# A change to a kernel

A Trainium2 kernel in raw Bass. Each change is traced through the code before it is run; then its result is given, and at the end why.

## The inputs

From the reference program:

~~~python
kernel_name = 'mk_adaln_d2_jaxref_r8_daa2c0'
~~~

The reference program's inputs, by name, type and shape:

~~~text
L0_attn_hidden_states: float32 [8, 512, 256]
L0_attn_w_qkv: float32 [256, 384]
L0_attn_k_pos: float32 [8, 16, 8]
L0_attn_v_pos: float32 [8, 16, 8]
L0_attn_k_cw1: float32 [128, 128]
L0_attn_k_cb1: float32 [128]
L0_attn_k_cw2: float32 [128, 8]
L0_attn_k_cb2: float32 [8]
L0_attn_v_cw1: float32 [128, 128]
L0_attn_v_cb1: float32 [128]
L0_attn_v_cw2: float32 [128, 8]
L0_attn_v_cb2: float32 [8]
L0_attn_mem_ck: float32 [8, 1, 8]
L0_attn_mem_cv: float32 [8, 1, 8]
L0_attn_w_gate: float32 [256, 96]
L0_attn_b_gate: float32 [96]
L0_attn_w_out: float32 [256, 256]
L0_ffn_gate_weight: float32 [32, 128, 256]
L0_ffn_up_weight: float32 [32, 128, 256]
L0_ffn_down_weight: float32 [32, 256, 128]
L0_ffn_topk_idx: int32 [2048, 4]
L0_ffn_topk_weight: float32 [2048, 4]
L0_c: float32 [8, 256]
L0_wmod: float32 [256, 1536]
L1_attn_c_attn_w: float32 [256, 768]
L1_attn_c_attn_b: float32 [768]
L1_attn_c_proj_w: float32 [256, 256]
L1_attn_c_proj_b: float32 [256]
L1_attn_cam_gate: float32 [128]
L1_attn_cam_w0: float32 [1]
L1_attn_cam_w1: float32 [1]
L1_ffn_ln_w: float32 [256]
L1_ffn_ff_ln_w: float32 [256]
L1_ffn_wq: float32 [256, 2048]
L1_ffn_wk: float32 [256, 512]
L1_ffn_wv: float32 [256, 512]
L1_ffn_wo: float32 [2048, 256]
L1_ffn_wg: float32 [256, 16]
L1_ffn_w1: float32 [16, 256, 256]
L1_ffn_w3: float32 [16, 256, 256]
L1_ffn_w2: float32 [16, 256, 256]
L1_c: float32 [8, 256]
L1_wmod: float32 [256, 1536]
~~~

## The kernel

This version passes the check below. Parts that the changes do not touch are left out, as marked.

~~~python
import math
from contextlib import ExitStack
import numpy as np
import concourse.bass as bass
from concourse import mybir
F32 = mybir.dt.float32
BF16 = mybir.dt.bfloat16
U32 = mybir.dt.uint32
I32 = mybir.dt.int32
ALU = mybir.AluOpType
ACT = mybir.ActivationFunctionType
AX = mybir.AxisListType.X
# ... lines 13 to 20 left out
        self.sem, self.n, self.total, self.values = sem, 0, 0, {}
    def tick(self, by=1):
        self.n += by
        return by
    def mark(self, step, by=1):
        self.n += by
        self.values[step] = self.n
        return by
    def at(self, step):
        return self.values[step] if step in self.values else 1
# ... lines 31 to 35 left out
    def take(self, signal, step):
        i = self.k % len(self.banks)
        self.k += 1
        old, self.held[i] = self.held[i], (signal, step)
        self.bank[step] = self.banks[i]
        return self.banks[i], old
    def of(self, step):
        return self.bank[step]
# ... lines 44 to 46 left out
    def wait_ge(self, sem, value):
        return self
    def then_inc(self, sem, by):
        return self
# ... lines 51 to 58 left out
def vacate(e, old):
    if old:
        e.wait_ge(old[0].sem, old[0].at(old[1]))
# ... lines 62 to 136 left out
def program(nc, D, out):
    with ExitStack() as top:
        def sem(n):
            return top.enter_context(nc.semaphore(n))
        def sig(n):
            return Signal(sem(n))
        def sbt(ctx, n, shape, dt=F32):
            return ctx.enter_context(nc.sbuf_tensor(n, shape, dt))
        engines = (nc.tensor, nc.vector, nc.scalar, nc.gpsimd, nc.sync)
        PS = top.enter_context(nc.psum_tensor("PS", [128, 8, 512], F32))
        ident = sbt(top, "ident", [128, 128])
        ones = sbt(top, "ones", [128, 128])
        mb2 = sbt(top, "mb", [128, 2, 3, 256])
# ... lines 150 to 153 left out
        xout = out.rearrange("b (i p) d -> p (b i) d", p=128)
# ... lines 155 to 169 left out
        def load_mod(e, sig_, slot, step, layer, half, b):
            e.dma_start(mb2[:, slot, :, :].rearrange("p c d -> p (c d)"),
                        D["modr"][b:b + 1, layer, 768 * half:768 * half + 768].to_broadcast([128, 768])
                        ).then_inc(sig_.sem, sig_.mark(step, 16))
# ... lines 174 to 176 left out
        def dve_moments(e, dve, b, X):
            for i in range(4):
                chain(e, dve)
                e.bn_stats(st6[:, i, :], X(4 * b + i)).then_inc(dve.sem, dve.tick())
                chain(e, dve)
                e.bn_aggr(mv[:, i, :], st6[:, i, :]).then_inc(dve.sem, dve.tick())
            chain(e, dve)
            e.tensor_scalar(rs[:, 0, :], mv[:, :, 1], EPS, None, ALU.add).then_inc(dve.sem, dve.mark(("var", b)))
        def dve_normalise(e, act, dve, b, X, dst, mb, rows=(0, 1, 2, 3)):
            if 0 in rows:
                e.wait_ge(act.sem, act.at(("root", b)))
# ... lines 188 to 194 left out
                                       ).then_inc(dve.sem, dve.mark(("norm", b)))
        def act_root(e, act, dve, b, kind="root", var="var"):
# ... lines 197 to 207 left out
            e.wait_ge(act.sem, act.at((name + "root", b)))
# ... lines 209 to 235 left out
        def phase_a(ctx, slots, owner):
            def sb(n, shape, dt=F32):
                return sbt(ctx, "a_" + n, shape, dt)
            wq = sb("wq", [128, 2, 704])
# ... lines 240 to 268 left out
            Xa = sb("X", [128, 12, 256])
            h = sb("h", [128, 4, 256])
            hT = sb("hT", [128, 2, 512])
# ... lines 272 to 297 left out
            acc = sb("acc", [128, 2, 4, 256])
# ... lines 299 to 305 left out
            to = sb("to", [128, 128])
            oT = sb("oT", [128, 2, 128])
            tmp = sb("tmp", [128, 256])
            c_b, c_b2 = sig("a_rows"), sig("a_rowmod")
            pe, dve, act, c_in = sig("a_tensor"), sig("a_vector"), sig("a_scalar"), sig("a_inputs")
            c_s, c_kv, c_kr, c_out = sig("a_split"), sig("a_kv"), sig("a_kr"), sig("a_out")
            c_t, c_l, c_p, pool_ = sig("a_tokens"), sig("a_lists"), sig("a_project"), sig("a_pool")
            c_c, c_id, c_ch, c_z, c_m = sig("a_cond"), sig("a_ident"), sig("a_choices"), sig("a_zeros"), sig("a_modr")
            c_w = [sig(f"a_wmod{i}") for i in range(2)]
# ... lines 315 to 317 left out
            hot = acc[:, 1, :, :].rearrange("p i d -> p (i d)").bitcast(BF16).rearrange("p (c e) -> p c e", c=64)
# ... lines 319 to 329 left out
            onesb = small[:, 1104:1168].bitcast(BF16)
# ... lines 331 to 336 stand in the diff
            c_max = [sig(f"a_max{i}") for i in range(2)]
# ... lines 338 to 340 left out
            def X(g):
# ... lines 342 to 354 left out
            def chained(n):
                _, b, i, hf, kind, _, _, _ = quads[n]
# ... lines 357 to 372 left out
            def steps(prepare, compressed, probe, shift, moved, score, times, fold, turn, project, close, after):
# ... lines 374 to 390 left out
                for s in range(quads[-1][0] + 5):
# ... lines 392 to 404 left out
                        first += 1
# ... lines 406 to 412 stand in the diff
                    order = [(k / parts, side.piece) for k in range(parts)]
# ... lines 414 to 429 left out
            def idle(*a):
                return iter(())
            def sync(e):
                def load_x(b):
                    if b >= 3:
                        e.wait_ge(c_out.sem, c_out.at(("x", b - 3)))
                    e.dma_start(Xa[:, 4 * (b % 3):4 * (b % 3) + 4, :], xin[:, 4 * b:4 * b + 4, :]
# ... lines 437 to 443 stand in the diff
                    yield
                    yield
                    e.wait_ge(c_kv.sem, c_kv.at(("kv", b)))
# ... lines 447 to 465 left out
                    for j, s in enumerate((0, 1, 0, 2, 0, 1)):
                        for z in range(2):
                            e.dma_start(K6[8 * j:8 * j + 8, y, z, :, :],
                                        D["scr"][s, 0:64, 2, :].rearrange("(c d) t -> d c t", d=8)
                                        ).then_inc(c_k6[y].sem, c_k6[y].mark(("k6", b), 16))
                    for _ in range(6):
# ... lines 472 to 477 stand in the diff
                        e.wait_ge(c_m.sem, c_m.at(("md", 1)))
                    e.wait_ge(c_s.sem, c_s.at(("s", b)))
# ... lines 480 to 493 left out
                def moved(b, i):
                    e.wait_ge(act.sem, act.at(("shT", b, i)))
                    for kind in range(2):
                        for s in range(3):
                            row = (80, 96)[kind] + s
                            e.dma_start(Q6[row:row + 1, :, 128 * i:128 * i + 128],
                                        shT[32 * s:32 * s + 32, i % 2, kind, :]
                                        ).then_inc(c_max[i % 2].sem, c_max[i % 2].mark(("max", 4 * b + i), 16))
                def close(b):
                    e.wait_ge(dve.sem, dve.at(("x", b, 3)))
# ... lines 504 to 510 stand in the diff
                    if k == 0:
                        e.wait_ge(dve.sem, dve.at(("norm", b + 2)))
                        e.dma_start(mb2[:, b % 2, 0:2, :].rearrange("p c d -> p (c d)"),
                                    D["modr"][b:b + 1, 0, 768:1280].to_broadcast([128, 512])
                                    ).then_inc(c_b2.sem, c_b2.mark(("rows", b), 16))
                    elif k == 7:
                        e.wait_ge(dve.sem, dve.at(("norm", 8 + b)))
                        e.dma_start(D["brow"][512 * b:512 * b + 512, :].rearrange("(i p) d -> p i d", p=128),
                                    Xa[:, 4 * (b % 3):4 * (b % 3) + 4, :]).then_inc(c_b.sem, c_b.mark(("rows", b), 16))
                    elif k == 8 and b < 4:
                        e.wait_ge(c_b.sem, c_b.at(("rows", b)))
# ... lines 522 to 528 left out
                    e.dma_start(t[:], D[n]).then_inc(c_p.sem, c_p.mark("project", 16))
# ... lines 530 to 541 left out
                                ).then_inc(c_in.sem, c_in.mark("all", 16))
# ... lines 543 to 550 left out
            def tensor(e):
                def prepare(b):
                    def project(c0, n, free, step):
                        p, old = RM.take(*free)
                        vacate(e, old)
# ... lines 556 to 563 stand in the diff
                    e.wait_ge(dve.sem, dve.at(("hT", b, 0)))
                    e.wait_ge(act.sem, act.at(("hT", b, 1)))
                    if b == 0:
                        e.wait_ge(c_p.sem, c_p.at("project"))
# ... lines 568 to 585 left out
                        e.wait_ge(c_in.sem, c_in.at("all"))
# ... lines 587 to 701 left out
                                     start=False, stop=True).then_inc(pe.sem, pe.mark(("top", b, u, kind, gs[0])))
# ... lines 703 to 711 left out
                             ).then_inc(pe.sem, pe.mark(("top", b, u, kind, gs[0])))
# ... lines 713 to 774 left out
                    e.wait_ge(dve.sem, dve.at(("acc", 4 * (4 * b + i) + 3)))
# ... lines 776 to 778 left out
                def project(b, i):
                    p, old = RP.take(dve, ("y", b, i))
                    vacate(e, old)
                    e.wait_ge(act.sem, act.at(("oT", b, i)))
                    for k in range(2):
                        e.matmul(p[:, 0:256], oT[:, k, :], wo[:, k, :], start=(k == 0), stop=(k == 1)
                                 ).then_inc(pe.sem, pe.mark(("y", b, i)))
# ... lines 786 to 814 left out
                e.wait_ge(c_id.sem, c_id.at("ident"))
                steps(prepare, compressed, probe, idle, moved, score, times, fold, turn, project, idle, idle)
# ... lines 817 to 825 stand in the diff
                    yield
# ... lines 827 to 847 left out
                        e.wait_ge(c_in.sem, c_in.at("all"))
# ... lines 849 to 919 left out
                            ).then_inc(c_ch.sem, c_ch.mark("all", 16))
# ... lines 921 to 929 left out
            def vector(e):
# ... lines 931 to 941 left out
                def split3_bits(dst, src, rest, step):
# ... lines 943 to 950 left out
                    e.tensor_tensor(rest, rest, dst[1], ALU.subtract).then_inc(dve.sem, dve.tick())
# ... lines 952 to 970 stand in the diff
                        dve_normalise(e, act, dve, b, X, h, mb, (k,))
                        if k < 3:
# ... lines 973 to 979 stand in the diff
                        starts()
# ... lines 981 to 986 left out
                        e.wait_ge(c_p.sem, c_p.at("project"))
# ... lines 988 to 1023 left out
                        e.wait_ge(c_in.sem, c_in.at("all"))
# ... lines 1025 to 1059 left out
                def compressed(b, i):
# ... lines 1061 to 1067 left out
                    e.tensor_reduce(z4[:, 0, :], cs[:], AX, ALU.max).then_inc(dve.sem, dve.mark(("top", b, i)))
# ... lines 1069 to 1124 left out
                    e.tensor_tensor(ac.rearrange("p (a d) -> p a d", d=8), ac.rearrange("p (a d) -> p a d", d=8),
# ... lines 1126 to 1131 stand in the diff
                    n = (96 if i else 128) if kind else 128 * i + 128
                    c = 4 * hh + gs[0]
                    e.wait_ge(pe.sem, pe.at(("top", b, u, kind, gs[0])))
# ... lines 1135 to 1137 left out
                                    ).then_inc(dve.sem, dve.mark(("top", b, u, kind, gs[0])))
# ... lines 1139 to 1143 left out
                def fold(n):
                    _, b, i, hf, kind, _, _, _ = quads[n]
# ... lines 1146 to 1159 left out
                    e.tensor_tensor(av, av, tv, ALU.add).then_inc(dve.sem, dve.mark(("acc", c)))
                def after(b, k):
# ... lines 1162 to 1176 left out
                    elif 3 <= k < 7:
                        if k == 3:
                            e.wait_ge(c_out.sem, c_out.at(("x", b)))
                            e.wait_ge(c_b2.sem, c_b2.at(("rows", b)))
# ... lines 1181 to 1186 stand in the diff
                def choices():
                    e.wait_ge(c_ch.sem, c_ch.at("all"))
# ... lines 1189 to 1192 left out
                                    ).then_inc(dve.sem, dve.mark("hot"))
# ... lines 1194 to 1293 left out
            def pool(e):
                e.memset(v9[:], 1.0).then_inc(pool_.sem, pool_.tick())
                chain(e, pool_)
                e.memset(qsp[64:128, :, 2, :], 0.0).then_inc(pool_.sem, pool_.mark("zero"))
                e.dma_start(tok[:], D["tok"]).then_inc(c_t.sem, c_t.mark("tok", 16))
# ... lines 1299 to 1305 stand in the diff
                    yield
                    e.wait_ge(dve.sem, dve.at(("top", b, i)))
# ... lines 1308 to 1315 left out
                def times(n):
                    if n == 0:
                        e.wait_ge(dve.sem, dve.at("slots"))
                    if n % 3 == 0 and n < 192:
                        c = n // 3
                        e.wait_ge(act.sem, act.at(("exp", 3 * c, 3)))
                        e.indirect_dma_start(D["list"], bass.IndirectOffsetOnAxis(slots[:, c:c + 1], 0),
# ... lines 1323 to 1329 stand in the diff
                return sbt(ctx, "bc_" + n, shape, dt)
            T = 48
            lnw, wk, wv, wq, y0, h0, hT0, W = first
            order = (4, 5, 6, 7, 0, 1, 2, 3)
            Xs = sb("X", [128, 32, 256])
# ... lines 1335 to 1338 left out
            ids = sb("ids", [128, T, 2], U32)
# ... lines 1340 to 1350 left out
            mc = sb("mod", [128, 3, 3, 256])
            h = sb("h", [128, 4, 256])
            hT = sb("hT", [128, 2, 512])
# ... lines 1354 to 1380 left out
            def steps(front, main, tile, begin):
                for _ in front(0):
                    pass
                ahead, mains, t = iter(()), [], 0
                for s in range(94):
                    if s % 10 == 0 and s < 80:
                        mains.append(main(s // 10))
                    if s % 10 == 4 and s < 70:
                        ahead = front(s // 10 + 1)
                    if s >= 66:
                        begin(s - 77)
                    next(ahead, None)
                    for pieces in (mains[-3:-1], mains[-1:]):
                        if t < T + 2:
                            tile(t)
                            t += 1
                        for m in pieces:
                            next(m, None)
            def idle(*a):
                return iter(())
            def sync(e):
                def mod(n):
                    e.dma_start(mc[:, n % 3, :, :].rearrange("p c d -> p (c d)"),
                                D["modr"][order[n]:order[n] + 1, 1, 0:768].to_broadcast([128, 768])
                                ).then_inc(c_mc[n % 3].sem, c_mc[n % 3].mark(n, 16))
                def rows(b):
                    e.dma_start(Xs[:, 4 * b:4 * b + 4, :], xout[:, 4 * b:4 * b + 4, :]
                                ).then_inc(c_x[b].sem, c_x[b].mark("x", 16))
# ... lines 1409 to 1424 left out
                def begin(k):
# ... lines 1426 to 1430 left out
                    elif k == -1:
                        for w, n in ((wk, "wk1"), (wq, "wq1"), (wv, "wv1")):
                            e.dma_start(w[:], D[n]).then_inc(c_fw.sem, c_fw.tick(16))
# ... lines 1434 to 1448 stand in the diff
                e.dma_start(ba[:], D["ba1"]).then_inc(c_in.sem, c_in.tick(16))
                e.dma_start(bv[:], D["bv1"].to_broadcast([128, 256])).then_inc(c_in.sem, c_in.tick(16))
                e.dma_start(lw[:, 0:1], D["cw0"]).then_inc(c_in.sem, c_in.tick(16))
                e.dma_start(lw[:, 1:2], D["cw1c"]).then_inc(c_in.sem, c_in.tick(16))
# ... lines 1453 to 1467 stand in the diff
                for t in range(T):
# ... lines 1469 to 1484 left out
                                                 ).then_inc(c_y[b].sem, c_y[b].mark("rows", 16))
# ... lines 1486 to 1489 left out
                        e.wait_ge(c_in.sem, c_in.at("all"))
                    pe_columns(e, pe, dve, act, R, "hT", (dve, ("norm", n)), h, n)
                    yield
                    e.wait_ge(dve.sem, dve.at(("hT", n, 0)))
                    e.wait_ge(act.sem, act.at(("hT", n, 1)))
# ... lines 1495 to 1648 left out
                        e.wait_ge(dve.sem, dve.at(("top", n, kind, i)))
# ... lines 1650 to 1688 left out
                            e.wait_ge(c_w.sem, c_w.at("all"))
                        e.wait_ge(c_x[b].sem, c_x[b].at("x"))
                        e.wait_ge(c_y[b].sem, c_y[b].at("rows"))
# ... lines 1692 to 1720 left out
                        e.wait_ge(pe.sem, pe.at(("hT", n - 1, 1)))
# ... lines 1722 to 1730 left out
                        e.wait_ge(c_in.sem, c_in.at("all"))
# ... lines 1732 to 1805 left out
                                        ).then_inc(dve.sem, dve.mark(("top", n, kind, i)))
# ... lines 1807 to 1844 left out
                            e.wait_ge(act.sem, act.at(("hroot", 99)))
# ... lines 1846 to 1876 left out
        def phase_d(ctx, slots, owner, tally, ti, tt, first):
# ... lines 1878 to 1889 left out
            HT = sb("HT", [128, 2, 512])
# ... lines 1891 to 1900 left out
            lg = sb("lg", [128, 4, 16])
            top = sb("top", [128, 4, 8])
# ... lines 1903 to 1921 left out
            c_in, c_b, c_n, c_x, c_o = sig("d_inputs"), sig("d_table"), sig("d_new"), sig("d_x"), sig("d_out")
            c_mb = [sig(f"d_mod{i}") for i in range(2)]
            c_q = [sig(f"d_q{i}") for i in range(4)]
            c_k = [sig(f"d_k{i}") for i in range(2)]
            c_p = [sig(f"d_pairs{i}") for i in range(2)]
            S = Ring([PS[:, 0:2, :], PS[:, 2:4, :]])
            TX = Ring([PS[:, 4, :], PS[:, 5, :], PS[:, 6, :], PS[:, 7, :]])
# ... lines 1929 to 1942 left out
            projects = []
# ... lines 1944 to 1964 stand in the diff
                for m in sorted(ahead):
# ... lines 1966 to 1979 stand in the diff
                    if n >= 5 and n % 2 and (n - 5) // 2 < 4 * N:
                        turn((n - 5) // 2, 0)
                    if n < 8 * N:
# ... lines 1983 to 1988 stand in the diff
                        if 0 <= b < 8 and n - 64 * (b + 1) in late:
                            after(*late[n - 64 * (b + 1)], b)
                    if n < 7 * N and n % N in ahead:
                        before(*ahead[n % N], n // N + 1)
            def idle(*a):
                return iter(())
            def sync(e):
                def before(piece, k, b):
# ... lines 1997 to 2000 left out
                        e.wait_ge(dve.sem, dve.at(("lg", b - 2)))
# ... lines 2002 to 2013 left out
                def after(piece, k, b):
# ... lines 2015 to 2017 left out
                    elif piece == "x2":
                        if b < 7:
                            e.wait_ge(dve.sem, dve.at(("norm", b + 1)))
# ... lines 2021 to 2023 left out
                        if b == 7:
# ... lines 2025 to 2028 left out
                            e.dma_start(tab, D["tiles"]).then_inc(c_b.sem, c_b.mark("table", 16))
                            e.dma_start(lte, D["lte"]).then_inc(c_b.sem, c_b.mark("table", 16))
# ... lines 2031 to 2038 stand in the diff
                        for s in range(2):
                            if kind == "q":
                                r, sem_ = 64 * (g % 2) + 32 * s, c_q[a % 2 * 2 + c]
# ... lines 2042 to 2052 stand in the diff
                    for k in range(2):
                        p, old = TX.take(act, (name, b, k))
# ... lines 2055 to 2059 left out
                def before(piece, k, b):
                    if piece == "hT" and b:
                        columns("hT", h, ("h", b), b)
                def after(piece, k, b):
# ... lines 2064 to 2068 left out
                        e.wait_ge(act.sem, act.at(("HT", b)))
# ... lines 2070 to 2072 left out
                                         start=(k == 0), stop=(k == 1)).then_inc(pe.sem, pe.mark(("lg", b)))
                    elif piece == "rank":
                        p, old = TX.take(dve, ("rank", b))
                        vacate(e, old)
                        e.wait_ge(dve.sem, dve.at(("hot", b)))
                        e.matmul(p[:, 0:64], below[:], hot[:].rearrange("p i e -> p (i e)"), start=True, stop=False)
                        for i in range(1, 4):
                            for j in range(i):
                                e.matmul(p[:, 16 * i:16 * i + 16], onesb[:], hot[:, j, :], start=False,
                                         stop=(i == 3 and j == 2))
# ... lines 2083 to 2106 stand in the diff
                    p, old = S.take(act, ("exp", n))
# ... lines 2108 to 2113 left out
                    for r in range(2):
                        rows = slice(64 * r, 64 * r + 64)
# ... lines 2116 to 2157 left out
                        e.wait_ge(c_in.sem, c_in.at("all"))
# ... lines 2159 to 2166 left out
            def scalar(e):
                def before(piece, k, b):
# ... lines 2169 to 2176 left out
                            e.wait_ge(pe.sem, pe.at(("hT", b, k)))
                            e.activation(hT2[:, b % 2, k, :], TX.of(("hT", b, k)), ACT.Copy
                                         ).then_inc(act.sem, act.mark(("hT", b, k)))
                        act.mark(("hT", b), 0)
                def after(piece, k, b):
                    if piece == "h2root":
                        act_root(e, act, dve, b, "h2root", "h2var")
                    elif piece == "HT":
                        for k in range(2):
                            e.wait_ge(pe.sem, pe.at(("HT", b, k)))
                            e.activation(HT[:, k, :], TX.of(("HT", b, k)), ACT.Copy
                                         ).then_inc(act.sem, act.mark(("HT", b, k)))
                        act.mark(("HT", b), 0)
# ... lines 2190 to 2201 stand in the diff
                    nk = 128 * i + 128
# ... lines 2203 to 2224 left out
            def vector(e):
                def moments(row, i):
                    chain(e, dve)
                    e.bn_stats(st6[:, i, :], row).then_inc(dve.sem, dve.tick())
                    chain(e, dve)
                    e.bn_aggr(mv[:, i, :], st6[:, i, :]).then_inc(dve.sem, dve.tick())
# ... lines 2231 to 2241 left out
                        e.wait_ge(act.sem, act.at((name + "root", b)))
# ... lines 2243 to 2262 left out
                            e.wait_ge(c_mb[b % 2].sem, c_mb[b % 2].at(("mod", b)))
# ... lines 2264 to 2272 left out
                                e.wait_ge(pe.sem, pe.at(("HT", b - 2)))
# ... lines 2274 to 2283 left out
                            e.wait_ge(pe.sem, pe.at(("hT", b + 1)))
# ... lines 2285 to 2294 left out
                        e.tensor_tensor(xb[:], xb[:], y, ALU.add).then_inc(dve.sem, dve.mark(("xa", b)))
                    elif piece == "lg":
                        e.wait_ge(pe.sem, pe.at(("lg", b)))
                        e.tensor_copy(lg[:].rearrange("p i e -> p (i e)"), TX.of(("lg", b))[:, 0:64]
                                      ).then_inc(dve.sem, dve.mark(("lg", b)))
# ... lines 2300 to 2307 left out
                                        ).then_inc(dve.sem, dve.mark(("ge", b)))
# ... lines 2309 to 2317 left out
                                        ).then_inc(dve.sem, dve.mark(("hot", b)))
                    elif piece == "rank":
                        p = TX.of(("rank", b))
                        e.wait_ge(pe.sem, pe.at(("rank", b)))
# ... lines 2322 to 2326 left out
                                        ).then_inc(dve.sem, dve.mark(("rank", b)))
                    elif piece == "gates":
                        e.wait_ge(act.sem, act.at(("ge", b)))
# ... lines 2330 to 2357 left out
                def table():
# ... lines 2359 to 2386 left out
                    e.tensor_tensor(tt[:, 1, :], tl[:, 0, :], tl[:, 2, :], ALU.subtract).then_inc(dve.sem, dve.tick())
# ... lines 2388 to 2405 stand in the diff
                    nk = 128 * i + 128
                    if n == 0:
                        e.wait_ge(c_in.sem, c_in.at("all"))
# ... lines 2409 to 2430 left out
                def collect(J):
                    b, _, i, _, _ = unit(4 * J)
# ... lines 2433 to 2438 left out
            def pool(e):
                def after(piece, j, b):
                    if piece == "meta":
                        if j == 0:
                            e.wait_ge(dve.sem, dve.at(("pos", b)))
                            e.wait_ge(c_n.sem, c_n.at("new"))
                        for m in (2 * j, 2 * j + 1):
# ... lines 2446 to 2453 stand in the diff
                        kind_, a_, c_ = previous[key]
                        sem_ = c_q[a_ % 2 * 2 + c_] if kind_ == "q" else c_k[c_]
                        e.wait_ge(sem_.sem, sem_.at(previous[key]))
                    e.wait_ge(dve.sem, dve.at(key))
                    e.tensor_tensor(rr[:, 0, :], tr_[:, 0, 0, :], tr_[:, 1, 1, :], ALU.subtract
                                    ).then_inc(pool_.sem, pool_.tick())
                    e.tensor_tensor(rr[:, 1, :], tr_[:, 0, 1, :], tr_[:, 1, 0, :], ALU.add
                                    ).then_inc(pool_.sem, pool_.mark(key))
                def scores(n):
                    if n:
# ... lines 2464 to 2477 stand in the diff
                                    zr[:, n % 7, :].unsqueeze(2).to_broadcast([128, 2, nk]), ALU.mult
                                    ).then_inc(pool_.sem, pool_.mark(("p", n)))
                steps(idle, after, project, scores, idle, idle, idle, idle, idle)
            return ((tensor, vector, scalar, pool, sync),
                    (pe, dve, act, pool_, c_in, c_r, c_wo, c_b, c_n, c_x, c_o, *c_mb, *c_q, *c_k, *c_p), (S, TX))
        def phase_e(ctx, ti, tt, W):
            def sb(n, shape, dt=F32):
                return sbt(ctx, "e_" + n, shape, dt)
            T = 72
            Xs = sb("X", [128, 32, 256])
            place = sb("place", [128, 1])
            kept = sb("kept", [128, 144])
            to = sb("to", [128, 8, 2], U32)
# ... lines 2491 to 2516 left out
                def rows(t):
                    if t >= 4:
                        e.wait_ge(pe.sem, pe.at(("xT", t - 4)))
                        e.wait_ge(dve.sem, dve.at(("gates", t - 4)))
                    for a in range(2):
                        k = 2 * t + a
                        row = e.value_load(ti[0:1, 0, k:k + 1], min_val=0, max_val=17 * 4096 - 128)
                        e.dma_start(xg[:, t % 4, a, :], D["xrow"][bass.ds(row, 128), :]
                                    ).then_inc(c_g[t % 4].sem, c_g[t % 4].mark(("rows", t), 16))
# ... lines 2526 to 2529 left out
                                ).then_inc(c_gb.sem, c_gb.mark("all", 16))
# ... lines 2531 to 2562 left out
                    e.wait_ge(c_g[t % 4].sem, c_g[t % 4].at(("rows", t)))
# ... lines 2564 to 2709 left out
        W = sbt(top, "W", [128, 24576])
# ... lines 2711 to 2782 left out
def kernel(**inputs):
# ... lines 2784 to 2787 left out
    for name, a in layouts({k: np.asarray(v) for k, v in inputs.items()}).items():
        arrays["in_" + name] = a
        aps[name] = nc.dram_tensor("in_" + name, a.shape, mybir.dt.from_np(a.dtype), kind="ExternalInput").ap()
    aps["kvs"] = nc.dram_tensor("kvs", (128, 512), F32, kind="Internal").ap()
    aps["list"] = nc.dram_tensor("list", (96 * 128, 1), U32, kind="Internal").ap()
    aps["brow"] = nc.dram_tensor("brow", (2048, 256), F32, kind="Internal").ap()
    aps["yrow"] = nc.dram_tensor("yrow", (96 * 128, 256), F32, kind="Internal").ap()
    aps["scr"] = nc.dram_tensor("scr", (3, 128, 3, 512), BF16, kind="Internal").ap()
    aps["xrow"] = nc.dram_tensor("xrow", (17 * 4096, 265), F32, kind="Internal").ap()
# ... lines 2797 to 2803 left out
~~~

## The check

Each version is built for the chip and then run in the instruction-level simulator with its race detector on. The run must end, and the outputs must be finite and agree with the reference within bounds. A version can fail by a data race, a semaphore race, a deadlock, NaN or inf, wrong values, a read of memory that it has not written, or a refusal by the build. The simulator fills memory that was never written with NaN and refuses most reads of bytes that still belong to an earlier tile. The race detector takes semaphore waits and drains, with what follows from them, as order. Queue order serves between TensorE's matmuls and transposes, except in the row-tile case below; on another engine it does not order a compute instruction's write after an earlier compute instruction's read, whatever the distance. It also counts as data races, when nothing orders them, two engines on one PSUM bank and 32-partition quadrant, reads included; two matmuls from different row tiles of one tiling mode into one bank and quadrant; and two Pool instructions in which different Q7 cores both read or both write the same 16 partitions, the cores being counted from each operand's start partition. A wait on an engine's compute instruction covers its earlier compute instructions. Most reads of SBUF or PSUM bytes last written under another tensor's name are refused, padding included.

## Change 1, to the kernel above

~~~diff
--- before.py
+++ after.py
@@ -331,6 +331,7 @@
             silu = small[:, 1168:1200].rearrange("p (l k b) -> p l k b", l=2, k=2)
             c_x = [sig(f"a_x{i}") for i in range(3)]
             c_mb = [sig(f"a_mod{i}") for i in range(2)]
+            c_gate = [sig(f"a_gate{i}") for i in range(2)]
             c_k6 = [sig(f"a_k6{i}") for i in range(2)]
             c_q6 = [sig(f"a_q6{i}") for i in range(2)]
             c_sel = [sig(f"a_sel{i}") for i in range(2)]
@@ -406,7 +407,7 @@
                     if not work and ended < first:
                         work = [(multiply, ended, s)]
                         ended += 1
-                    want = (2.2 * (u + 1) if u < 15 else 33 + 32 * (u - 14) / 15) if b < 8 else 0
+                    want = (2.2 * (u + 1) if u < 15 else 33 + 30 * (u - 14) / 15) if b < 8 else 0
                     parts = math.ceil(max(want - ran, 0))
                     ran += parts
                     looks = [(probe, b, u, *look) for look in probes(u // 8)] if b < 8 else []
@@ -437,7 +438,7 @@
                                 ).then_inc(c_x[b % 3].sem, c_x[b % 3].mark(("x", b), 16))
                 def prepare(b):
                     y = b % 2
-                    for _ in range(10):
+                    for _ in range(8):
                         yield
                     e.wait_ge(dve.sem, dve.at(("kv", b)))
                     e.dma_start(D["kvs"], kv[:]).then_inc(c_kv.sem, c_kv.mark(("kv", b), 16))
@@ -472,6 +473,12 @@
                         yield
                 def compressed(b, i):
                     qc = slice(128 * i, 128 * i + 128)
+                    if i == 1 and 1 <= b < 7:
+                        y = (b + 1) % 2
+                        e.wait_ge(dve.sem, dve.at(("norm", 8 + b - 3 if 3 <= b < 7 else b - 1)))
+                        e.dma_start(mb2[:, y, 0:2, :].rearrange("p c d -> p (c d)"),
+                                    D["modr"][b + 1:b + 2, 0, 0:512].to_broadcast([128, 512])
+                                    ).then_inc(c_mb[y].sem, c_mb[y].mark(("mod", b + 1), 16))
                     if b:
                         e.wait_ge(pe.sem, pe.at(("scored", b - 1, i)))
                     elif i == 0:
@@ -504,7 +511,8 @@
                     e.dma_start(xout[:, 4 * b:4 * b + 4, :], Xa[:, 4 * (b % 3):4 * (b % 3) + 4, :]
                                 ).then_inc(c_out.sem, c_out.mark(("x", b), 16))
                     if b + 2 < 8:
-                        load_mod(e, c_mb[b % 2], b % 2, ("mod", b + 2), 0, 0, b + 2)
+                        e.dma_start(mb2[:, b % 2, 2, :], D["modr"][b + 2:b + 3, 0, 512:768].to_broadcast([128, 256])
+                                    ).then_inc(c_gate[b % 2].sem, c_gate[b % 2].mark(("gate", b + 2), 16))
                     if b == 4:
                         load_x(7)
                 def after(b, k):
@@ -556,8 +564,10 @@
                         for k in range(2):
                             e.matmul(p[0:n, :], wq[:, k, c0:c0 + n], hT[:, k, :], start=(k == 0), stop=(k == 1)
                                      ).then_inc(pe.sem, pe.mark(step))
-                    for _ in range(6):
-                        yield
+                    yield
+                    yield
+                    yield
+                    yield
                     pe_columns(e, pe, dve, act, RM, "hT", (dve, ("norm", b)), h, b)
                     yield
                     yield
@@ -817,9 +827,8 @@
             def scalar(e):
                 def prepare(b):
                     y = b % 2
-                    yield
                     act_root(e, act, dve, b)
-                    for _ in range(6):
+                    for _ in range(5):
                         yield
                     act_columns(e, pe, act, RM, "hT", hT, 0, b)
                     yield
@@ -952,19 +961,20 @@
                     yield 1
                     chain(e, dve)
                     e.tensor_copy(dst[2], rest).then_inc(dve.sem, dve.mark(step))
+                def moments(b):
+                    e.wait_ge(c_x[b % 3].sem, c_x[b % 3].at(("x", b)))
+                    dve_moments(e, dve, b, X)
                 def prepare(b):
                     y = b % 2
                     mb = mb2[:, y, :, :]
-                    e.wait_ge(c_x[b % 3].sem, c_x[b % 3].at(("x", b)))
-                    dve_moments(e, dve, b, X)
                     if b == 0:
+                        moments(0)
                         groups()
                         modulation(0)
                         gates(0)
                         prefix()
                         modulation(1)
                         total()
-                    yield
                     yield
                     e.wait_ge(c_mb[y].sem, c_mb[y].at(("mod", b)))
                     for k in range(4):
@@ -973,7 +983,7 @@
                             yield 1
                     if b == 0:
                         gates(1)
-                    for _ in range(5):
+                    for _ in range(4):
                         yield
                     dve_columns(e, pe, dve, RM, "hT", hT, 0, b)
                     if b == 0:
@@ -1126,6 +1136,8 @@
                                     z4[:, 3, :].unsqueeze(2).to_broadcast([128, 32, 8]), ALU.mult
                                     ).then_inc(dve.sem, dve.tick())
                     yield
+                    if i == 3 and b < 7:
+                        moments(b + 1)
                     yield
                 def probe(b, u, kind, gs):
                     i, hh = u // 8, u % 8
@@ -1181,6 +1193,8 @@
                         dve_normalise(e, act, dve, 8 + b, lambda g: X(g - 32), Xa[:, 4 * (b % 3):4 * (b % 3) + 4, :],
                                       mb2[:, b % 2, :, :], (k - 3,))
                 def project(b, i):
+                    if i == 0 and b >= 2:
+                        e.wait_ge(c_gate[b % 2].sem, c_gate[b % 2].at(("gate", b)))
                     e.wait_ge(pe.sem, pe.at(("y", b, i)))
                     dve_add_gated(e, dve, X(4 * b + i), RP.of(("y", b, i))[:, 0:256], tmp[:], mb2[:, b % 2, :, :],
                                   ("y", b, i), ("x", b, i))
@@ -1299,7 +1313,7 @@
                 e.dma_start(D["list"], D["list0"]).then_inc(c_t.sem, c_t.mark("tok", 16))
                 e.wait_ge(c_t.sem, c_t.at("tok"))
                 def prepare(b):
-                    for _ in range(21):
+                    for _ in range(19):
                         yield
                 def compressed(b, i):
                     yield
@@ -1323,7 +1337,7 @@
                                              tok[:, c // 4:c // 4 + 1], None).then_inc(c_l.sem, c_l.tick(16))
                 steps(prepare, compressed, idle, idle, idle, idle, times, idle, idle, idle, idle, idle)
             return ((tensor, vector, scalar, pool, sync),
-                    (pe, dve, act, c_in, c_c, c_id, c_ch, c_z, c_m, *c_w, c_s, c_kv, c_kr, c_out, c_t, c_l, c_p, c_b, c_b2, pool_, *c_x, *c_mb, *c_k6, *c_q6, *c_sel, *c_max),
+                    (pe, dve, act, c_in, c_c, c_id, c_ch, c_z, c_m, *c_w, c_s, c_kv, c_kr, c_out, c_t, c_l, c_p, c_b, c_b2, pool_, *c_x, *c_mb, *c_gate, *c_k6, *c_q6, *c_sel, *c_max),
                     (RP, RM, RO))
         def phase_bc(ctx, slots, owner, first):
             def sb(n, shape, dt=F32):
@@ -1434,15 +1448,27 @@
                 def tile(t):
                     if t + 3 < T:
                         weights(t + 3)
+                    if t == 0:
+                        e.dma_start(Xs[:, 20:32, :], xout[:, 20:32, :]).then_inc(c_x[5].sem, c_x[5].mark("x", 16))
+                        mod(1)
+                        mod(2)
+                    elif 8 <= t < 12:
+                        rows(t - 8)
+                    elif t == 12:
+                        e.dma_start(tw[:], D["tw"].rearrange("(i p) k -> p i k", p=128)).then_inc(c_w.sem, c_w.tick(16))
+                    elif 13 <= t < 17:
+                        a = t - 13
+                        e.dma_start(gb[:, a, :], D["modr"][a:a + 1, 0, 1280:1536].to_broadcast([128, 256])
+                                    ).then_inc(c_w.sem, c_w.mark("all", 16))
                     if t >= 2:
                         e.wait_ge(dve.sem, dve.at(("out", t - 2)))
                         e.dma_start(D["yrow"][256 * t - 512:256 * t - 256, :].rearrange("(p a) d -> p (a d)", a=2),
                                     ob[:, (t - 2) % 3, :, :].rearrange("p a d -> p (a d)")
                                     ).then_inc(c_o[(t - 2) % 3].sem, c_o[(t - 2) % 3].mark(t - 2, 16))
+                e.dma_start(ids[:], D["list"].rearrange("(t p a) c -> p t (a c)", p=128, a=2)
+                            ).then_inc(c_i.sem, c_i.mark("ids", 16))
                 e.dma_start(Xs[:, 16:20, :], xout[:, 16:20, :]).then_inc(c_x[4].sem, c_x[4].mark("x", 16))
                 mod(0)
-                e.dma_start(ids[:], D["list"].rearrange("(t p a) c -> p t (a c)", p=128, a=2)
-                            ).then_inc(c_i.sem, c_i.mark("ids", 16))
                 for t in range(3):
                     weights(t)
                 e.dma_start(wa[:], D["wa1"]).then_inc(c_in.sem, c_in.tick(16))
@@ -1453,15 +1479,6 @@
                 e.dma_start(bp[:], D["bp1"].to_broadcast([128, 256])).then_inc(c_in.sem, c_in.tick(16))
                 e.dma_start(cg[:], D["cg1"]).then_inc(c_in.sem, c_in.tick(16))
                 e.dma_start(wp[:], D["wp1"]).then_inc(c_in.sem, c_in.mark("all", 16))
-                mod(1)
-                mod(2)
-                e.dma_start(Xs[:, 20:32, :], xout[:, 20:32, :]).then_inc(c_x[5].sem, c_x[5].mark("x", 16))
-                for b in range(4):
-                    rows(b)
-                e.dma_start(tw[:], D["tw"].rearrange("(i p) k -> p i k", p=128)).then_inc(c_w.sem, c_w.tick(16))
-                for a in range(4):
-                    e.dma_start(gb[:, a, :], D["modr"][a:a + 1, 0, 1280:1536].to_broadcast([128, 256])
-                                ).then_inc(c_w.sem, c_w.mark("all", 16))
                 steps(idle, main, tile, begin)
             def pool(e):
                 e.wait_ge(c_i.sem, c_i.at("ids"))
@@ -1944,21 +1961,21 @@
             for b in range(-1, 8):
                 n = 64 * b + 1
                 if b >= 0:
-                    projects += [(n, ("v", b, 1)), (n + 12, ("k", b, 1))]
+                    projects += [(n if b else -9, ("v", b, 1)), (n + 12, ("k", b, 1))]
                     projects += [(n + 16 * hp + 4 + 4 * hh, ("q", 4 * b + hp + 1, hh)) for hp in range(3)
                                  for hh in range(2)]
                 if b < 7:
                     projects += [(n + 44, ("k", b + 1, 0)), (n + 52, ("q", 4 * b + 4, 0)), (n + 56, ("q", 4 * b + 4, 1)),
-                                 (n + 60 if b >= 0 else 1, ("v", b + 1, 0))]
+                                 (n + 60 if b >= 0 else -10, ("v", b + 1, 0))]
             projects.sort()
             turned = [key for n, key in projects if key[0] != "v"]
             previous = dict(zip(turned[1:], turned))
-            ahead = {24: ("x", 0), 28: ("stats", 0), 29: ("stats", 1), 30: ("root", 0), 31: ("norm", 0),
-                     32: ("norm", 1), 33: ("norm", 2), 34: ("norm", 3), 35: ("hstats", 0), 36: ("hstats", 1),
-                     38: ("hroot", 0), 39: ("h", 0), 40: ("h", 1), 41: ("hT", 0)}
+            ahead = {22: ("x", 0), 26: ("stats", 0), 27: ("stats", 1), 28: ("root", 0), 29: ("norm", 0),
+                     30: ("norm", 1), 31: ("norm", 2), 32: ("norm", 3), 33: ("hstats", 0), 34: ("hstats", 1),
+                     36: ("hroot", 0), 38: ("h", 0), 39: ("h", 1), 41: ("hT", 0)}
             late = {-22: ("x2", 0), -1: ("square", 0), 3: ("square", 1), 7: ("square", 2), 11: ("square", 3),
-                    12: ("h2root", 0), 14: ("h2", 0), 15: ("h2", 1), 16: ("HT", 0), 17: ("gate", 0),
-                    18: ("xa", 0), 19: ("lg", 0), 21: ("top", 0), 22: ("hot", 0), 23: ("ge", 0), 24: ("rank", 0),
+                    12: ("h2root", 0), 14: ("h2", 0), 15: ("h2", 1), 17: ("gate", 0), 18: ("HT", 0),
+                    19: ("xa", 0), 20: ("lg", 0), 21: ("top", 0), 22: ("hot", 0), 23: ("ge", 0), 24: ("rank", 0),
                     26: ("gates", 0), 27: ("place", 0)}
             late.update((28 + j, ("meta", j)) for j in range(8))
             def steps(before, after, project, scores, spread, turn, times, out_proj, collect):
@@ -1966,14 +1983,15 @@
                     before(*ahead[m], 0)
                 for n, key in projects:
                     if n < 0:
-                        project(*key)
+                        project(*key, 0)
+                        project(*key, 1)
                 for n in range(9 * N):
                     if n >= 13 and n % 4 == 1 and (n - 13) // 4 < 2 * N:
                         collect((n - 13) // 4)
                     if n < 8 * N:
                         for n_, key in projects:
                             if n_ == n:
-                                project(*key)
+                                project(*key, 0)
                         scores(n)
                     if n >= 6 and n % 2 == 0 and (n - 6) // 2 < 4 * N:
                         turn((n - 6) // 2, 1)
@@ -1983,6 +2001,9 @@
                         spread(n)
                     if n >= 10 and n % 4 == 2 and (n - 10) // 4 < 2 * N:
                         times((n - 10) // 4)
+                    for n_, key in projects:
+                        if n_ == n - 1 and n:
+                            project(*key, 1)
                     if n >= 12 and n % 4 == 0 and (n - 12) // 4 < 2 * N:
                         out_proj((n - 12) // 4)
                     for b in (n // N - 1, n // N):
@@ -2031,8 +2052,8 @@
                     elif piece == "lg":
                         e.wait_ge(dve.sem, dve.at(("xa", b)))
                         e.dma_start(xout[:, 4 * b:4 * b + 4, :], xb[:]).then_inc(c_o.sem, c_o.mark(("x", b), 16))
-                def project(kind, a, c):
-                    if kind == "v":
+                def project(kind, a, c, half):
+                    if kind == "v" or half == 0:
                         return
                     e.wait_ge(pool_.sem, pool_.at((kind, a, c)))
                     for g in range(4):
@@ -2042,11 +2063,19 @@
                                 e.dma_start(q[r:r + 32, a % 2, c, g // 2, :], rr[32 * g:32 * g + 32, s, :]
                                             ).then_inc(sem_.sem, sem_.mark((kind, a, c), 16))
                                 continue
-                            for r in (32 * s, 64 + 32 * s):
+                            for r in (32 * s, 64 + 32 * s) if a or c else (32 * s,):
                                 e.dma_start(kd[r:r + 32, c, g, :], rr[32 * g:32 * g + 32, s, :]
                                             ).then_inc(c_k[c].sem, c_k[c].mark((kind, a, c), 16))
+                def new(n):
+                    k = n - 5
+                    if 0 <= k < 17:
+                        e.dma_start(D["xrow"][4096 * k:4096 * k + 256, :], D["row0"]).then_inc(c_n.sem, c_n.tick(16))
+                    elif 17 <= k < 51:
+                        r = (k - 17) // 2 * 256
+                        e.dma_start(D[f"acc{k % 2}"][r:r + 256, :], D["zero0"].to_broadcast([256, 256])
+                                    ).then_inc(c_n.sem, c_n.mark("new", 16))
                 e.dma_start(rope[:], D["rope1"]).then_inc(c_r.sem, c_r.mark("rope", 16))
-                steps(before, after, project, idle, idle, idle, idle, idle, idle)
+                steps(before, after, project, new, idle, idle, idle, idle, idle)
             def tensor(e):
                 def columns(name, src, ready, b):
                     e.wait_ge(dve.sem, dve.at(ready))
@@ -2083,24 +2112,23 @@
                         for i in range(4):
                             e.matmul(p[:, 64:80], onesb[:], hot[:, i, :], start=(i == 0), stop=(i == 3)
                                      ).then_inc(pe.sem, pe.mark(("rank", b)))
-                def project(kind, a, c):
+                def project(kind, a, c, s):
                     b = a // 4 if kind == "q" else a
                     if b:
                         e.wait_ge(act.sem, act.at(("hT", b)))
-                    for s in range(2):
-                        p, old = TX.take(act if kind == "v" else dve, (kind, a, c, s))
-                        vacate(e, old)
-                        for k in range(2):
-                            for x in range(2):
-                                if kind == "v":
-                                    o = 128 * (2 * c + s) + 64 * x
-                                    l, r = hT2[:, b % 2, k, o:o + 64], wv[:, k, :]
-                                else:
-                                    w, o = (wq, 512 * (a % 4) + 256 * c) if kind == "q" else (wk, 256 * c)
-                                    o += 128 * s + 64 * x
-                                    l, r = w[:, k, o:o + 64], hT2[:, b % 2, k, :]
-                                e.matmul(p[64 * x:64 * x + 64, :], l, r, start=(k == 0), stop=(k == 1)
-                                         ).then_inc(pe.sem, pe.mark((kind, a, c, s)))
+                    p, old = TX.take(act if kind == "v" else dve, (kind, a, c, s))
+                    vacate(e, old)
+                    for k in range(2):
+                        for x in range(2):
+                            if kind == "v":
+                                o = 128 * (2 * c + s) + 64 * x
+                                l, r = hT2[:, b % 2, k, o:o + 64], wv[:, k, :]
+                            else:
+                                w, o = (wq, 512 * (a % 4) + 256 * c) if kind == "q" else (wk, 256 * c)
+                                o += 128 * s + 64 * x
+                                l, r = w[:, k, o:o + 64], hT2[:, b % 2, k, :]
+                            e.matmul(p[64 * x:64 * x + 64, :], l, r, start=(k == 0), stop=(k == 1)
+                                     ).then_inc(pe.sem, pe.mark((kind, a, c, s)))
                 def scores(n):
                     b, hp, i, hh, f = unit(n)
                     nk, a = 128 * i + 128, 4 * b + hp
@@ -2190,12 +2218,17 @@
                     elif piece == "ge":
                         e.wait_ge(dve.sem, dve.at(("ge", b)))
                         e.activation(ge[:], ge[:], ACT.Exp).then_inc(act.sem, act.mark(("ge", b)))
-                def project(kind, a, c):
+                def project(kind, a, c, s):
+                    if (kind, a, c, s) == ("k", 0, 0, 1):
+                        e.wait_ge(pool_.sem, pool_.at((kind, a, c)))
+                        for g in range(4):
+                            for x in range(2):
+                                e.dma_start(kd[64 + 32 * x:96 + 32 * x, c, g, :], rr[32 * g:32 * g + 32, x, :]
+                                            ).then_inc(c_k[c].sem, c_k[c].tick(16))
                     if kind == "v":
-                        for s in range(2):
-                            e.wait_ge(pe.sem, pe.at((kind, a, c, s)))
-                            e.activation(vt[:, a % 2, 2 * c + s, :], TX.of((kind, a, c, s)), ACT.Copy
-                                         ).then_inc(act.sem, act.mark((kind, a, c, s)))
+                        e.wait_ge(pe.sem, pe.at((kind, a, c, s)))
+                        e.activation(vt[:, a % 2, 2 * c + s, :], TX.of((kind, a, c, s)), ACT.Copy
+                                     ).then_inc(act.sem, act.mark((kind, a, c, s)))
                         act.mark((kind, a, c), 0)
                 def spread(n):
                     b, hp, i, hh, f = unit(n)
@@ -2388,18 +2421,17 @@
                     e.scalar_tensor_tensor(ti[:, 0, :], tt[:, 0, :], 4096.0, tl[:, 2, :], ALU.mult, ALU.add
                                            ).then_inc(dve.sem, dve.tick())
                     e.tensor_scalar(ti[:, 1, :], tt[:, 0, :], 15.0, None, ALU.min).then_inc(dve.sem, dve.mark("table"))
-                def project(kind, a, c):
+                def project(kind, a, c, s):
                     if kind == "v":
                         return
                     key, w = (kind, a, c), 0 if kind == "q" else 1
                     if key not in previous:
                         e.wait_ge(c_r.sem, c_r.at("rope"))
-                    if key in previous:
+                    if key in previous and s == 0:
                         e.wait_ge(pool_.sem, pool_.at(previous[key]))
-                    for s in range(2):
-                        e.wait_ge(pe.sem, pe.at((kind, a, c, s)))
-                        e.tensor_tensor(tr_[:, :, s, :], TX.of((kind, a, c, s)).unsqueeze(1).to_broadcast([128, 2, 512]),
-                                        rope[:, :, w, :], ALU.mult).then_inc(dve.sem, dve.mark((kind, a, c, s)))
+                    e.wait_ge(pe.sem, pe.at((kind, a, c, s)))
+                    e.tensor_tensor(tr_[:, :, s, :], TX.of((kind, a, c, s)).unsqueeze(1).to_broadcast([128, 2, 512]),
+                                    rope[:, :, w, :], ALU.mult).then_inc(dve.sem, dve.mark((kind, a, c, s)))
                     dve.mark(key, 0)
                 def scores(n):
                     b, hp, i, hh, f = unit(n)
@@ -2446,8 +2478,8 @@
                             e.indirect_dma_start(D["xrow"], bass.IndirectOffsetOnAxis(pos[:, b % 2, m:m + 1], 0),
                                                  h[:, m // 4, :], None
                                                  ).then_inc(c_p[b % 2].sem, c_p[b % 2].mark(("row", b), 16))
-                def project(kind, a, c):
-                    if kind == "v":
+                def project(kind, a, c, half):
+                    if kind == "v" or half == 0:
                         return
                     key = (kind, a, c)
                     if key in previous:
@@ -2464,14 +2496,7 @@
                         scale(n - 1)
                     if n == 8 * N - 1:
                         scale(n)
-                def new(k):
-                    if k < 17:
-                        e.dma_start(D["xrow"][4096 * k:4096 * k + 256, :], D["row0"]).then_inc(c_n.sem, c_n.tick(16))
-                    elif k < 51:
-                        r = (k - 17) // 2 * 256
-                        e.dma_start(D[f"acc{k % 2}"][r:r + 256, :], D["zero0"].to_broadcast([256, 256])).then_inc(c_n.sem, c_n.mark("new", 16))
                 def scale(n):
-                    new(n)
                     nk = 128 * (n // 4 % 4) + 128
                     e.wait_ge(dve.sem, dve.at(("inv", n)))
                     e.tensor_tensor(ef[:, n % 7, :, 0:nk], ef[:, n % 7, :, 0:nk],
~~~

### Trace

1. Hunks in order.
- Phase a: new pair `c_gate`. The side quota's late term takes 30, not 32. Sync `prepare` yields 10→8.
- Sync `compressed(b, 1)` for 1<=b<7 now loads `mb2[:, y, 0:2]` for b+1. `close` loads only `mb2[:, b % 2, 2]`.
- Tensor yields 6→4. Scalar 1+6→5, with `act_root` one slot earlier. Vector 2+5→1+4. Pool 21→19.
- `dve_moments` for b+1 moves into vector `compressed(b, 3)`. `project(b, 0)` gains a `c_gate` wait, and the tuple gains `*c_gate`.
- Phase bc: the `ids` load goes first. `mod(1)`, `mod(2)`, Xs 20:32, `rows`, `tw` and `gb` move into `tile`.
- Phase d: v projections of block 0 move to n<0, `project` is split in halves, and `ahead` and `late` are retimed. `new` moves from Pool to sync. Half of the first `kd` fill goes to the scalar queue.

2. Side pieces: do all engines lose the same count? Sync 10→8, tensor 6→4, scalar 7→5, pool 21→19, vector 7→5. Each loses two, and the quota at u = 29 drops from 65 to 63. `moments` in `compressed` sits between two existing yields and adds none. The counts agree.

3. `mb2` rows 0:2, slot (b+1)%2: who used it last?
- b=1: the new load replaces mod 0 and waits `("norm", 0)`.
- b=2: it waits `("norm", 1)`.
- b=3: slot 0 held mod 2, then the second-half rows that `after(0, 0)` loaded once `("norm", 2)` was met. Their reader is normalise 8, and the wait is `8 + 3 - 3` = 8.
- b=6: slot 1 held mod 5 and then the rows of block 3, read by normalise 11. The wait is 11.
The next overwriter, where there is one, is `after(b-1, 0)`, which waits `("norm", b + 1)`, and that norm waits `c_mb`. Both directions are ordered by these waits.

4. Row 2, the gate. `close(b)` waits `("x", b, 3)`, the last gated add, then writes slot b%2 for b+2. `project(b, 0)` waits `c_gate[b % 2]` for b>=2. Gates 0 and 1 come with the full initial loads, whose call is left out; `load_mod` covers 768 columns. `("gate", b+4)` is issued only after `("x", b+2, 3)`, so it cannot satisfy the earlier wait. The `after` rows touch 0:2 only.

5. Could sync hang at the new wait on norm 8+b-3? It needs `after(b-3, 0)` earlier on sync. That piece waits only `norm(b-1)`, so it belongs to a span well before block b's compression. The scheduler lines 374 to 429 are partly left out, so this placement is inferred rather than seen.

6. `mv`, `rs` and `st6` are shared between moments(b+1) and `after(b')`. Could `after` fall between the moved moments and their norm?
- `after(b-1, 3)` waits `c_b2`, whose DMA waits `norm(b+1)`, so its rows come after that norm.
- `after(b-2, 8)` on sync reloads X for b+1 when b-2<4, and moments(b+1) waits for it through `c_x`. Its normalise pieces (k 3 to 6) precede k 8 on the shared schedule.
So the interval from moments(b+1) to norm(b+1) looks clear of these pieces, given that `compressed(b, 3)` precedes `prepare(b+1)`. The shortened prepare and the mod load at `compressed(b, 1)` fit only that order. `load_x(7)` comes at `close(4)`, before moments(7) in `compressed(6, 3)`. Scalar `act_root` waits the `var` mark, so starting earlier is safe.

7. Phase bc. `steps` calls `tile(0)` before the first `next(main0)`, so `mod(1)` and `mod(2)` precede anything `main` may issue on `c_mc`. `front(1)` starts at s=4, while `tile(0)` is at s=0. `rows(0..3)` fall in tiles 8 to 11, s=4 and 5; `front(4)` starts at s=34. `c_w` totals 16+64=80, complete at tile 16, s=8. Its `"all"` value is unchanged, since the tick still precedes the marks. Moving `ids` first crosses no printed wait.

8. Projects at n<0, b=-1 giving n=-63: k00 at -19, q00 at -11, v00 at -10, v01 at -9, q01 at -7. Ten TX takes reuse four banks. v00 waits the vacate of an earlier Vector reader, and v01 likewise; all were consumed earlier in the same order. `wv` shares `c_fw` with `wk` and `wq`, three increments of 16; where tensor waits for it is left out. An intermediate value would be ambiguous for `wq` as well.

9. The split at n>=0: starts within block 1 are 65, 69, 73, 77, 85, 89, 101, 105, 109, 117, 121, 125. None is adjacent, so half 1 at the end of n+1 never crosses another project. For v(b,1), half 1 lands in step 64b+2, and block b's first `times` is at 64b+10. `dve.mark(key, 0)` is overwritten by half 1; tensor, vector, scalar, pool, sync is the order in the returned tuple, so Pool reads the final value. `tr_` overwrite: half 0 waits `pool_.at(previous[key])`, and half 1 follows that same wait.

10. The `kd` fill for k00. Scalar issues 4*2=8 DMAs to rows 64 to 127, and sync 4*2=8 to rows 0 to 63, disjoint. Source slice x matches the old s. Scalar is traced before sync, so its ticks bring `c_k[0]` to 128 and sync's marks bring it to 256. Pool's q00 waits `c_k[0]` at `previous[key]` = 256, so `rr` is not overwritten under either queue. Only the full sum meets 256, so the early counts of HWDGE, which the Trainium skill's DMA page describes, cannot pass it. Scalar's wait for Pool depends on Vector and tensor work already issued: no cycle.

11. `new` on sync: k=0 to 50 at n=5 to 55, 51 DMAs, 816. Pool waits `"new"` at meta of block 0, n=92. HWDGE cannot cast; `xrow` is F32, and the dtypes of `row0`, `zero0` and `acc` are left out. A cast is taken to be unlikely.

12. Late order: `gate` 17, `HT` 18, `xa` 19, `lg` 20. `xa` still precedes `lg`, and tensor `lg` waits `act.at(("HT", b))`. `x` at 22 follows sync's `lg` at 20. `h` at 38 follows meta at 35, and `hT` at 41 follows `h` at 39. The readers of `hT2` from two blocks back ended at local 42 of the previous block.

13. Weighing: no printed line shows a fault. The riskiest new access is the `mb2[:, y, 0:2]` load in `compressed`, closed by the wait on `8 + b - 3` or `b - 1`; next is the moved moments on shared `mv` and `rs`, which rest on the order of pieces on the shared schedule. The remaining doubt is a deadlock or wrong values from unseen scheduler lines. The forecast is a pass.

Verdict before the run: it passes the check (chance of passing: 77 in 100).

### Result

The version passed the check. It also gave the right result on a Trainium2 chip.

## Why change 1 passed

A near version failed with a semaphore race:

~~~text
SemaphoreRace: Pool (I-53188) waits for semaphore $202 d_k0 >= 128, which can be met by SP (I-54968) (incremented it to 16), Activation (I-49392) (incremented it to 32), SP (I-54969) (incremented it to 48), Activation (I-49393) (incremented it to 64), SP (I-54970) (incremented it to 80), Activation (I-49394) (incremented it to 96), SP (I-54971) (incremented it to 112), Activation (I-49395) (incremented it to 128) and also by Activation (I-49394) (incremented it to 96), SP (I-54971) (incremented it to 112), Activation (I-49395) (incremented it to 128), SP (I-54972) (incremented it to 144), Activation (I-49396) (incremented it to 160), SP (I-54973) (incremented it to 176), Activation (I-49397) [cut]
~~~

From that version to this one:

~~~diff
--- before.py
+++ after.py
@@ -2225,5 +2225,5 @@
                             for x in range(2):
                                 e.dma_start(kd[64 + 32 * x:96 + 32 * x, c, g, :], rr[32 * g:32 * g + 32, x, :]
-                                            ).then_inc(c_k[c].sem, c_k[c].mark((kind, a, c), 16))
+                                            ).then_inc(c_k[c].sem, c_k[c].tick(16))
                     if kind == "v":
                         e.wait_ge(pe.sem, pe.at((kind, a, c, s)))
~~~

The easiest place to break is `c_k[0]` during the first key fill, now split between sync and scalar. Scalar issues 4 × 2 = 8 DMAs to rows 64 to 127, and sync issues 8 to rows 0 to 63; each adds 16, so the semaphore ends at 256. Before Pool overwrites `rr` for the first query project, it executes `e.wait_ge(sem_.sem, sem_.at(previous[key]))`, which must mean all 256.

The line that keeps this right is scalar's `.then_inc(c_k[c].sem, c_k[c].tick(16))`. `tick` adds to `n` without writing `values`, so only sync's `mark` defines the step.

The near version used `mark` in scalar. Its message shows Pool waiting for `d_k0 >= 128`, met by four SP and four Activation increments, or by other mixtures. Pool could then overwrite `rr` while copies still read it. The returned tuple lists scalar, pool, sync. Scalar's 128 was probably recorded just before Pool read it, while with `tick` a 256 from an earlier dry pass survives; that driver is left out.

The rule deciding the race is the message's: different increments can meet the wait. The Trainium skill's DMA page adds that with two DMAs in flight on one semaphore an intermediate value does not show which has landed. The printed `tick` and `mark` explain the difference.

The trace in hindsight. The forecast was right. Step 10 decided it: 128 + 128 = 256, and only the full sum frees `rr`. Step 10 takes Pool's 256 for granted: Pool stands before sync in the tuple, so the value must already be recorded, and the trace never says that `tick` rather than `mark` preserves it. Steps 5 and 6 rested on scheduler lines left out, step 8 left the `c_fw` wait open, and step 11 guessed that no cast is needed. The pass settles these for the simulator; the correct chip result supports them there.

To carry over. When DMAs of one step are split over two issuing queues that share a semaphore, check that every wait takes the combined total, or that the increments it leaves out are ordered after the wait or after those it counts, and which queue's bookkeeping call records that total when the waiting engine is traced.
